# A change to a kernel

A Trainium2 kernel in raw Bass. Each change is traced through the code before it is run; then its result is given, and at the end why.

## The inputs

The reference program's inputs, by name, type and shape:

~~~text
L0_attn_inputs: float32 [4, 2048, 256]
L0_attn_rotation_params: float32 [16, 16]
L0_attn_entangle_params: float32 [16, 16]
L0_ffn_W_r: float32 [256, 256]
L0_ffn_W_k: float32 [256, 256]
L0_ffn_W_v: float32 [256, 256]
L0_ffn_mu_r: float32 [256]
L0_ffn_mu_k: float32 [256]
L1_attn_wq: float32 [256, 256]
L1_attn_wk: float32 [256, 256]
L1_attn_wv: float32 [256, 256]
L1_attn_w1: float32 [1024, 256]
L1_attn_b1: float32 [1024]
L1_attn_w2: float32 [256, 1024]
L1_attn_b2: float32 [256]
L1_attn_g1: float32 [256]
L1_attn_be1: float32 [256]
L1_attn_g2: float32 [256]
L1_attn_be2: float32 [256]
L1_ffn_w_gate: int32 [768, 256]
L1_ffn_w_up: int32 [768, 256]
L1_ffn_w_down: int32 [256, 768]
~~~

## The kernel

This version passes the check below. Parts that the changes do not touch are left out, as marked.

~~~python
import concourse.bass as bass
from concourse import mybir
from concourse.alu_op_type import AluOpType as ALU
from contextlib import ExitStack
F32, FP16, I32 = mybir.dt.float32, mybir.dt.float16, mybir.dt.int32
ACT = mybir.ActivationFunctionType
AX = mybir.AxisListType
P = 128
B, T, C = 4, 2048, 256
EPS = 1e-5
H, D = 16, 16
NHD = B * H
BB = T // P
NB = B * BB
BANK = 512
QC = T // BANK
GH = P // D
GROUPS = NHD // GH
# ... lines 19 to 24 left out
STRIP = 64
# ... lines 26 to 28 left out
COPIES = (0, STRIP)
# ... lines 30 to 40 left out
N = 512
NC = B * T // N
CB = T // N
K4 = N // P
KC = C // P
F1, F2 = 1024, 768
M1, M2 = F1 // P, F2 // P
HG, DG = 4, 32
# ... lines 49 to 58 left out
FLOAT_COLS = sum(k * n for _, k, n in FLOAT_WEIGHTS)
INT_COLS = sum(k * n for _, k, n in INT_WEIGHTS)
EARLY = 4
PART_GAP = 3
FRONT_FIRST = 17
PERIOD = 18
PIECES = {0: ("turn_n0", 0), 1: ("turn_n1", 0), 2: ("k0", 1), 3: ("k1", 1), 4: ("mix_r0", 0), 5: ("mix_r1", 0), 6: ("mix_k0", 0), 7: ("mix_k1", 0), 8: ("v0", 1),
          9: ("val0", 0), 10: ("val1", 0), 11: ("v1", 1), 12: ("kv", 1), 13: ("q0", 1), 14: ("q1", 1), 16: ("turn_u0", 0), 17: ("turn_u1", 0)}
LOAD_IN, IN0, IN1, IN2 = 14, 15, 16, 17
LEAD = max(0, CB + 1 - EARLY)
FIRST_STEP, LAST_STEP = IN0 - PERIOD, EARLY * PERIOD + IN2 + 1
def front_at(head):
    return (2, 10) if head // GH + 1 == GROUPS or head % 2 else (2,)
def piece_of(step):
    name, lag = PIECES.get(step % PERIOD, (None, 0))
# ... lines 74 to 97 left out
    def __init__(self, eng, sem, base=0):
        self.eng, self.sem, self.base, self.n = eng, sem, base, 0
# ... lines 100 to 106 left out
        self.wait()
def slot_of(at):
    at %= GH * HALVES
# ... lines 110 to 116 stand in the diff
        xs = sb("xs", [P, XBUFS * BB, C])
        result = sb("result", [P, 2, BB, D])
        identb = sb("identb", [P, P], FP16)
        neghalf = sb("neghalf", [P, BB])
        rot_row, ent_row = sb("rot_row", [P, C]), sb("ent_row", [P, C])
# ... lines 122 to 129 left out
        widest_weight = sb("widest_weight", [P, 2])
# ... lines 131 to 137 left out
        sums = sb("sums", [P, BANK])
        recip = sb("recip", [P, QC, QC])
        chunk_max, neg_max = sb("chunk_max", [P, BB, QC]), sb("neg_max", [P, BB])
        max_split = sb("max_split", [P, BB, P], FP16)
# ... lines 142 to 148 stand in the diff
        fr_kact, fr_qc = fr_xr, flat(fr_q).rearrange("p (k n) -> p k n", k=KC)
        fr_norms = ("attn", "x1", "f", "x2")
        fr_stats = sb("fr_stats", [P, K4, 6])
# ... lines 152 to 156 left out
        ps = ctx.enter_context(nc.psum_tensor("ps", [P, 8, BANK], F32))
# ... lines 158 to 161 left out
        rot_loaded, weights_loaded, weights_ready, widest_weight_ready = sem("rot_loaded"), sem("weights_loaded"), sem("weights_ready"), sem("widest_weight_ready")
# ... lines 163 to 197 left out
        def _(sp):
# ... lines 199 to 208 left out
            def first_queries(r):
# ... lines 210 to 214 left out
                sp.sem_inc(waited, 1)
# ... lines 216 to 218 left out
            def load_operands(head, group, e):
                buf = e % 2
                if head == 1:
                    sp.wait_ge(keys_stored, ROUNDS * 16)
                    sp.sem_inc(waited, 1)
                if e == 0 and group > 0:
                    sp.wait_ge(split_stored, (group + 1) * ROUNDS * 16)
                    sp.sem_inc(waited, 1)
# ... lines 227 to 234 left out
            def load_weights():
                sp.dma_start(weight_mem[:, 0:FLOAT_COLS], floats).then_inc(weights_loaded, 16)
                sp.dma_start(weight_mem[:, FLOAT_COLS:].bitcast(I32), ints).then_inc(weights_loaded, 16)
                sp.dma_start(row_mem[:, :, :].rearrange("p a c -> p (a c)"), rows.partition_broadcast(P)).then_inc(weights_loaded, 16)
            heads_v = heads_out.rearrange("(b h) p (q n) -> b q p h n", b=B, q=CB)
            x_v = x_in.rearrange("b (q k p) c -> (b q) p k c", q=CB, p=P)
            def load_front(c):
# ... lines 242 to 248 left out
                sp.dma_start(fr_x[:, :, :], x_v[c]).then_inc(layer_sem("x0_loaded"), 16)
            def front(step):
                c, at = step // PERIOD, step % PERIOD
                if 0 <= c < EARLY and at == 12:
                    sp.wait_ge(layer_sem("x2_done"), c + 1)
                    sp.dma_start(x2_dram[c], flat(fr_x)).then_inc(layer_sem("x2_stored"), 16)
# ... lines 255 to 261 stand in the diff
                    sp.dma_start(q_dram[c - 2], flat(fr_q)).then_inc(layer_sem("q_stored"), 16)
            def store_result(head, buf):
                sp.wait_ge(result_read, head + 2)
                sp.dma_start(heads_out[bass.ds(head, 1)].rearrange("a p n -> p (a n)"),
# ... lines 266 to 296 left out
            for stored in (layer_sem("x2_stored"), layer_sem("n2_stored"), layer_sem("q_stored")):
                sp.wait_ge(stored, 16 * EARLY)
        @block.gpsimd
        def _(pool):
# ... lines 301 to 311 left out
            def widest_of(unit):
                pool.wait_ge(bound_ready, unit + 1)
                pool.partition_all_reduce(widest[:, 1, :], widest[:, 0, :], P, bass.bass_isa.ReduceOp.max).then_inc(widest_ready, 1)
# ... lines 315 to 321 stand in the diff
            for quarter in range(QUARTERS):
                inverse_std(quarter)
# ... lines 324 to 327 left out
            for head in range(NHD):
# ... lines 329 to 332 left out
                    inverse_std(norm_here(group, e))
                if bounds_here(group, e) is not None and bounds_here(group, e)[1]:
# ... lines 335 to 342 stand in the diff
            pe.sem_inc(probs_free, PROBS)
            pe.sem_inc(acc_free, 1)
            pe.sem_inc(max_free, 1)
            pe.sem_inc(result_read, 1)
# ... lines 347 to 351 left out
            def half_scores(i, slot, buf):
                j, half = i // 2, i % 2
                for n in range(2):
                    q0 = half * T // 2 + n * BANK
                    rows = slice(COPIES[n], COPIES[n] + STRIP)
# ... lines 357 to 359 left out
            def general_scores(head, group, e):
# ... lines 361 to 363 left out
                pe.sem_inc(waited, 1)
# ... lines 365 to 407 left out
                    src, ready = (fr_a, layer_sem("n1_done")) if stage[5] == "n" else (fr_u, layer_sem("u_done"))
# ... lines 409 to 539 left out
                    act.wait_ge(layer_sem("k_low"), c)
                    nc.scalar.activation(flat(fr_k), flat(fr_k), ACT.Exp).then_inc(layer_sem("k_exp_done"), 1)
                if at == 16 and 0 <= c - 1 < EARLY:
                    act.wait_ge(layer_sem("q_low"), c)
# ... lines 544 to 583 left out
        def _(dve):
# ... lines 585 to 724 left out
            def rows_of_fc(e):
                w1 = W["w1"]
# ... lines 727 to 795 left out
            def front_chain(step):
# ... lines 797 to 799 left out
                if at == 1 and 0 <= c < EARLY:
# ... lines 801 to 809 left out
                    dve.sem_inc(layer_sem("mixed"), 1)
# ... lines 811 to 814 left out
                if at == 8 and 0 <= c - 1 < EARLY:
                    dve.wait_ge(layer_sem("k_exp_done"), c)
                    fch.link(V.tensor_tensor(flat(fr_k), flat(fr_k), flat(fr_q), ALU.add))
                    dve.sem_inc(layer_sem("k_feat_done"), 1)
                if at == 10 and 0 <= c < EARLY:
                    front_stats("f", blk(fr_a), c, TWICE ** 2 * EPS)
                if at == 11 and 0 <= c < EARLY:
                    fch.link(front_apply("f", blk(fr_a), blk(fr_a), c))
                    fch.link(V.tensor_tensor(flat(fr_x), flat(fr_x), flat(fr_a), ALU.add))
                    dve.sem_inc(layer_sem("x2_done"), 1)
                    front_stats("x2", blk(fr_x), c)
                if at == 12 and 0 <= c < EARLY:
                    fch.link(front_apply("x2", blk(fr_a), blk(fr_x), c))
                    dve.sem_inc(layer_sem("n2_done"), 1)
                    fch.link(V.tensor_tensor(fr_ve_n2[:, :], fr_rstd["x2"][:, :], fr_rstd["x2"][:, :], ALU.mult))
                    fch.link(V.tensor_tensor(fr_ve_n2[:, :], fr_ve_n2[:, :], fr_mv["x2"][:, :, 1], ALU.mult))
                    V.tensor_scalar(fr_ve_n2[:, :], fr_ve_n2[:, :], EPS, None, ALU.add).then_inc(layer_sem("ve_n2"), 1)
                if at == 13 and 0 <= c < EARLY:
                    dve.wait_ge(layer_sem("rstd_n2"), c + 1)
                    for k in range(K4):
                        ins = V.scalar_tensor_tensor(fr_u[:, k, :], fr_a[:, k, :], fr_rstd_n2[:, k:k + 1], W["g1"], ALU.mult, ALU.mult)
                    fch.link(ins)
                    fch.link(V.tensor_tensor(fr_u, fr_u, W["be1"].unsqueeze(1).broadcast_to([P, K4, C]), ALU.add))
                    dve.sem_inc(layer_sem("u_done"), 1)
                if at == 17 and 0 <= c - 1 < EARLY:
                    dve.wait_ge(layer_sem("q_exp_done"), c)
# ... lines 841 to 847 stand in the diff
                    front_stats("attn", attn_blk, n)
                if at == IN1:
                    fch.link(front_apply("attn", attn_blk, attn_blk, n))
                    dve.wait_ge(layer_sem("x0_loaded"), 16 * (n + 1))
                    fch.link(V.tensor_tensor(fr_x[:, :, :].rearrange("p k (h d) -> p k h d", h=H), fr_x[:, :, :].rearrange("p k (h d) -> p k h d", h=H),
                                             fr_attn.rearrange("p h k d -> p k h d"), ALU.add))
                    front_stats("x1", blk(fr_x), n)
                if at == IN2:
                    fch.link(front_apply("x1", blk(fr_a), blk(fr_x), n))
                    dve.sem_inc(layer_sem("n1_done"), 1)
# ... lines 858 to 871 left out
            def first_half(head):
# ... lines 873 to 893 left out
                if last_group and e == 1:
                    dve.wait_ge(weights_loaded, 48)
                    here = weight_mem[:, FLOAT_COLS:]
# ... lines 897 to 942 left out
                        unit_of_heads(unit, True)
                    second_half(NHD - 1, False)
# ... lines 945 to 952 stand in the diff
STREAM = {stage: stream for stream, stages in STAGES.items() for stage in stages.split()}
PE_ORDER = {
    "fill": "mix uT k mix_r q mix_k val v kv".split(),
    "all": "fc0 mix fc1 uT fc2 fc3 mix_k nT mix_r val up0 up1 proj0 up2 up3 proj1 msg proj2 up4 up5 proj3 v k yT down0 down1 down2 kv q down3".split(),
    "thin": "mix uT msg q v mix_k mix_r val k yT kv".split(),
    "drain": "fc0 fc1 fc2 fc3 nT proj0 proj1 up0 up1 up2 up3 msg proj2 up4 up5 proj3 yT down0 down1 down2 down3".split()}
# ... lines 959 to 970 stand in the diff
    "all": "b2 x4 ffn f in0 x2 n2 msg in1 o".split(),
# ... lines 972 to 981 stand in the diff
def phase_of(streams):
    first, last = set("012"), set("lmabc")
    if "0" in streams and set("012lm") >= set(streams):
        return "thin"
    return "drain" if first.isdisjoint(streams) else "fill" if last.isdisjoint(streams) else "all"
def run(eng, orders, stages):
    def once(it, first, streams):
# ... lines 989 to 1000 left out
        for stage in orders[phase]:
            if stage in stages and STREAM[stage] in streams:
                stages[stage](it - SHIFT[STREAM[stage]], counter(stage))
    for first, end, streams in loops():
        if end - first == 1:
            once(first, first, streams)
# ... lines 1007 to 1020 stand in the diff
        k_feat = tok("k_feat")
        v_ones = sb("v_ones", [P, K4, KC, KVW])
        kv_diag = sb("kv_diag", [P, KC, MSGW])
        q_in = chan("q_in")
        n2_in, x3, y, o, x2_in, x4, n4, x4_kept, y_out = (tok(n) for n in ("n2_in", "x3", "y", "o", "x2_in", "x4", "n4", "x4_kept", "y_out"))
        yT, n4T = chan("yT"), chan("n4T")
# ... lines 1027 to 1034 left out
        w1_parts = w1_flat.bitcast(FP16).rearrange("p (s k f) -> p s k f", s=2, k=KC)
        w1_full = gated[:, :, :].rearrange("p a n -> p (a n)")[:, 0:KC * F1]
# ... lines 1037 to 1043 left out
        keep = sb("keep", [P, NC + 1])
        neghalf = sb("neghalf_k4", [P, K4])
        one_minus_mu = sb("one_minus_mu", [P, 2, KC])
        ps = ctx.enter_context(nc.psum_tensor("layers_ps", [P, 8, BANK], F32))
        banks = lambda a, n: ps[:, a:a + n, :]
        wide = lambda a, n: ps[:, a:a + n, :].rearrange("p a n -> p (a n)")
# ... lines 1050 to 1054 left out
        def _(sp):
# ... lines 1056 to 1059 left out
            def load_in(c, past):
                sp.wait_ge(sem("x1_done"), c)
                sp.dma_start(attn[:, :, :, :].rearrange("p h k d -> p h (k d)"),
                             heads_v[bass.ds(c // CB, 1), bass.ds(c % CB, 1)].rearrange("a b p h n -> p (a b h) n")).then_inc(sem("attn_loaded"), 16)
                sp.dma_start(x0[:, :, :], x_v[bass.ds(c, 1)].rearrange("a p k c -> p (a k) c")).then_inc(sem("x0_loaded"), 16)
            def load_msg(c, past):
                sp.wait_ge(sem("msg_mm"), c * K4)
                sp.wait_ge(sem("q_stored"), c * 16 + 16)
                sp.dma_start(flat(q_in), slab(q_dram, c)).then_inc(sem("q_loaded"), 16)
                sp.wait_ge(sem("x3_done"), c)
                sp.wait_ge(sem("n2_stored"), c * 16 + 16)
                sp.dma_start(flat(n2_in), slab(n2_dram, c)).then_inc(sem("n2_loaded"), 16)
            def load_x2(c, past):
                sp.wait_ge(sem("x4_done"), c)
                sp.wait_ge(sem("x2_stored"), c * 16 + 16)
                sp.dma_start(flat(x2_in), slab(x2_dram, c)).then_inc(sem("x2_loaded"), 16)
            def store_x2(c, past):
                sp.wait_ge(sem("x2_done"), c + 1)
                sp.dma_start(slab(x2_dram, c), flat(x2)).then_inc(sem("x2_stored"), 16)
            def store_n2(c, past):
                sp.wait_ge(sem("n2_done"), c + 1)
                sp.dma_start(slab(n2_dram, c), flat(n2)).then_inc(sem("n2_stored"), 16)
            def store_q(c, past):
                sp.wait_ge(sem("q_done"), c + 1)
                sp.dma_start(slab(q_dram, c), flat(q)).then_inc(sem("q_stored"), 16)
            def store_out(c, past):
                sp.wait_ge(sem("y_done"), c + 1)
                sp.dma_start(out_v[bass.ds(c, 1)].rearrange("a p k c -> p (a k) c"), y_out[:, :, :]).then_inc(sem("stored"), 16)
# ... lines 1088 to 1091 left out
        def _(pool):
# ... lines 1093 to 1099 left out
            def n2(c, past):
                pool.wait_ge(sem("ve_n2"), c + 1)
                pool.tensor_tensor(rstd_n2[:, :], ve_n2[:, :], neghalf[:, :], ALU.pow).then_inc(sem("rstd_n2"), 1)
            def add_b2(c, past):
# ... lines 1104 to 1112 stand in the diff
        @block.tensor
        def _(pe):
            def turn(src, done):
                for k in range(K4):
                    for h in range(KC):
                        last = nc.tensor.transpose(ps[:, h, k * P:(k + 1) * P], src[:, k, h * P:(h + 1) * P], ident[:, :])
# ... lines 1119 to 1156 left out
            def mix(c, past):
                pe.wait_ge(sem("n1_done"), c + 1)
                free_01(past)
                turn(n1, "mix_mm")
            def mix_r(c, past):
# ... lines 1162 to 1166 left out
            def mix_k(c, past):
                pe.wait_ge(sem("mixed"), c + 1)
                free_23(past)
                for i in range(KC):
                    last = chan_out(ps[:, 2 + i, :], W["wk"], i, xk)
                last.then_inc(sem("k_mm"), 1)
            def val(c, past):
                pe.wait_ge(sem("k_act_done"), c + 1)
                free_23(past)
                for k in range(K4):
                    last = tok_out(blocks(2)[:, k, :], k_act, k, W["wv"])
                last.then_inc(sem("val_mm"), 1)
            def turn_u(c, past):
                pe.wait_ge(sem("u_done"), c + 1)
                free_01(past)
                turn(u, "uT_mm")
            def attn_k(c, past):
                pe.wait_ge(sem("uT_done"), c + 1)
# ... lines 1185 to 1187 left out
                last.then_inc(sem("k2_mm"), 1)
            def attn_v(c, past):
# ... lines 1190 to 1193 left out
                last.then_inc(sem("v2_mm"), 1)
            def attn_q(c, past):
# ... lines 1196 to 1199 left out
                last.then_inc(sem("q_mm"), 1)
            def kv(c, past):
                pe.wait_ge(sem("v_read"), c + 1)
                free_23(past)
                for g in range(KC):
                    for k in range(K4):
# ... lines 1206 to 1211 stand in the diff
                free_23(past)
                free_45(past)
                for k in range(K4):
                    for g in range(KC):
                        last = nc.tensor.matmul(ps[:, MSG_BANKS[k], g * MSGW:(g + 1) * MSGW], q_in[:, g, k * P:(k + 1) * P], kv_diag[:, g, :], start=True, stop=True)
                    last.then_inc(sem("msg_mm"), 1)
            def turn_y(c, past):
                pe.wait_ge(sem("y_in_done"), c + 1)
                free_01(past)
                turn(y, "yT_mm")
# ... lines 1222 to 1228 stand in the diff
                    for i in range(part * M1 // 4, (part + 1) * M1 // 4):
                        if i >= 2:
                            pe.wait_ge(sem("gelu_done"), c * M1 + i - 1)
                        for w, y, k in products:
                            last = nc.tensor.matmul(ps[:, 6 + i % 2, :], w1_parts[:, w, k, i * P:(i + 1) * P], yT16[:, y, k, :],
# ... lines 1234 to 1236 left out
            def proj(k):
                def f(c, past):
                    pe.wait_ge(sem("gelu_done"), c * M1 + M1)
                    tok_out(blocks(6)[:, k, :], hT, k, W["w2"], M1).then_inc(sem("proj_mm"), 1)
                return f
            def turn_n4(c, past):
                pe.wait_ge(sem("n4_done"), c + 1)
                free_01(past)
                turn(n4, "nT_mm")
# ... lines 1246 to 1251 stand in the diff
                    for i, (w, done) in enumerate((("wg", "gate_mm"), ("wu", "up_mm"))):
                        if exact16:
                            for p in range(2):
                                for k in range(KC):
                                    last = nc.tensor.matmul(ps[:, a + i, :], W16[w][:, k, m * P:(m + 1) * P], n4T16[:, p, k, :],
# ... lines 1257 to 1261 left out
            def down(blk, exact16):
                def f(c, past):
                    if blk == 0:
                        pe.wait_ge(sem("gated_done" if exact16 else "up_read"), c * M2 + M2)
# ... lines 1266 to 1272 left out
                    else:
                        last = tok_out(dst, gated, blk, W["wd"], M2)
                    last.then_inc(sem("down_mm"), 1)
                return f
            def program(exact16):
                run(pe, PE_ORDER, {"mix": mix, "mix_r": mix_r, "mix_k": mix_k, "val": val, "uT": turn_u, "k": attn_k, "v": attn_v, "q": attn_q, "kv": kv, "msg": msg,
# ... lines 1279 to 1293 stand in the diff
        @block.scalar
        def _(act):
            A = nc.scalar.activation
            def mix(c, past):
                act.wait_ge(sem("mix_mm"), c + 1)
                act.wait_ge(sem("carried"), c + 1)
                A(n1T[:, :, 1:N + 1], banks(0, 2), ACT.Copy).then_inc(sem("n1T_done"), 1)
                act.wait_ge(sem("n1T_done"), c + 1)
                act.wait_ge(sem("k_mm"), c)
                act.wait_ge(sem("r_mm"), c)
                for dst, i in ((xk, 1), (xr, 0)):
                    for h in range(KC):
                        A(dst[:, h, :], n1T[:, h, 0:N], ACT.Copy, scale=one_minus_mu[:, i, h:h + 1]).then_inc(sem("mix_step"), 1)
            def mix_r(c, past):
                act.wait_ge(sem("r_mm"), c + 1)
                act.wait_ge(sem("x2_done"), c)
                A(flat(r_gate), wide(4, 2), ACT.Tanh, scale=0.5).then_inc(sem("r_read"), 1)
            def mix_k(c, past):
                act.wait_ge(sem("k_mm"), c + 1)
                act.wait_ge(sem("val_mm"), c)
                A(k_act[:, :, :], banks(2, 2), ACT.Relu).then_inc(sem("k_read"), 1)
                act.wait_ge(sem("k_read"), c + 1)
                A(k_act[:, :, :], k_act[:, :, :], ACT.Square).then_inc(sem("k_act_done"), 1)
            def turn_u(c, past):
                act.wait_ge(sem("uT_mm"), c + 1)
                act.wait_ge(sem("q_mm"), c)
# ... lines 1320 to 1322 left out
            def k_low(c, past):
                act.wait_ge(sem("k2_mm"), c + 1)
                act.wait_ge(sem("kv_mm"), c)
                A(k_feat[:, :, :], blocks(2), ACT.Relu, scale=-1.0).then_inc(sem("k_low"), 1)
            def q_low(c, past):
                act.wait_ge(sem("q_mm"), c + 1)
                act.wait_ge(sem("q_stored"), c * 16)
                A(q[:, :, :], banks(0, 2), ACT.Relu, scale=-1.0).then_inc(sem("q_low"), 1)
            def attn_v(c, past):
                act.wait_ge(sem("v2_mm"), c + 1)
                act.wait_ge(sem("kv_mm"), c)
                A(v_ones[:, :, :, 0:P], blocks(4).rearrange("p k (g n) -> p k g n", g=KC), ACT.Copy).then_inc(sem("v_read"), 1)
            def k_exp(c, past):
                act.wait_ge(sem("k_low"), c + 1)
                A(k_feat[:, :, :], k_feat[:, :, :], ACT.Exp, scale=-1.0).then_inc(sem("k_exp_done"), 1)
            def q_exp(c, past):
                act.wait_ge(sem("q_low"), c + 1)
                A(q[:, :, :], q[:, :, :], ACT.Exp, scale=-1.0).then_inc(sem("q_exp_done"), 1)
            def turn_y(c, past):
                act.wait_ge(sem("yT_mm"), c + 1)
                act.wait_ge(sem("fc_mm"), c * M1)
                A(yT16[:, 0, :, :], banks(0, 2), ACT.Copy, scale=NORM_SCALE).then_inc(sem("yT_high"), 1)
            def fc(part):
                def f(c, past):
                    if part == 0:
                        act.wait_ge(sem("proj_mm"), c * K4)
                    for i in range(part * M1 // 4, (part + 1) * M1 // 4):
                        act.wait_ge(sem("fc_mm"), c * M1 + i + 1)
                        A(hT[:, i, :], ps[:, 6 + i % 2, :], ACT.Gelu, scale=fc_scale[:, i:i + 1], bias=W["b1"][:, 0, i:i + 1]).then_inc(sem("gelu_done"), 1)
                return f
            def turn_n4(exact16):
                def f(c, past):
                    act.wait_ge(sem("nT_mm"), c + 1)
                    act.wait_ge(sem("up_mm"), c * M2)
                    if exact16:
                        A(n4T16[:, 0, :, :], banks(0, 2), ACT.Copy, scale=NORM_SCALE).then_inc(sem("n4_high"), 1)
                    else:
                        A(n4T[:, :, :], banks(0, 2), ACT.Copy).then_inc(sem("n4T_done"), 1)
                return f
            def keep_x1(c, past):
# ... lines 1363 to 1368 stand in the diff
                A(x4_kept[:, :, :], x4[:, :, :], ACT.Copy).then_inc(sem("x4_kept"), 1)
            def up(m, exact16):
                def f(c, past):
                    act.wait_ge(sem("gate_mm"), c * M2 + m + 1)
                    act.wait_ge(sem("gated_done" if exact16 else "up_read"), c * M2 + max(m - 1, 0))
                    A(gate[:, m % 2, :], ps[:, up_bank(m), :], ACT.Silu, scale=DEQUANT / NORM_SCALE if exact16 else DEQUANT).then_inc(sem("silu_done"), 1)
                return f
            def high(m):
                def f(c, past):
                    act.wait_ge(sem("up_read"), c * M2 + m + 1)
                    if m == 0:
                        act.wait_ge(sem("down_mm"), c * K4)
# ... lines 1381 to 1400 stand in the diff
        @block.vector
        def _(dve):
# ... lines 1403 to 1414 left out
            V.memset(keep[:, NC:NC + 1], 0.0).then_inc(sem("carried"), 1)
            def norm_stats(l, src, c, eps=EPS):
# ... lines 1417 to 1420 left out
                dve.sem_inc(sem("waited"), 1)
# ... lines 1422 to 1435 left out
            def in1(c, past):
                norm_apply("attn", attn_blk, attn_blk, c).then_inc(sem("attn_normed"), 1)
                dve.wait_ge(sem("attn_normed"), c + 1)
                dve.wait_ge(sem("x0_loaded"), c * 16 + 16)
                dve.wait_ge(sem("x1_kept"), c)
                V.tensor_tensor(x1[:, :, :].rearrange("p k (h d) -> p k h d", h=H), x0[:, :, :].rearrange("p k (h d) -> p k h d", h=H),
                                attn[:, :, :, :].rearrange("p h k d -> p k h d"), ALU.add).then_inc(sem("x1_done"), 1)
                dve.wait_ge(sem("x1_done"), c + 1)
                norm_stats("x1", blk(x1), c)
            def in2(c, past):
                dve.wait_ge(sem("mix_mm"), c)
                norm_apply("x1", blk(n1), blk(x1), c).then_inc(sem("n1_done"), 1)
            def mix(c, past):
                pairs = ((xk, "mu_k", 1), (xr, "mu_r", 0))
                dve.wait_ge(sem("mix_step"), (c + 1) * 2 * KC)
# ... lines 1451 to 1455 left out
                V.tensor_scalar(n1T[:, :, 0:1], n1T[:, :, N:N + 1], keep[:, bass.ds(c + 1, 1)], None, ALU.mult).then_inc(sem("carried"), 1)
            def f_layer(c, past):
                dve.wait_ge(sem("val_mm"), c + 1)
                dve.wait_ge(sem("r_read"), c + 1)
                V.scalar_tensor_tensor(flat(f), flat(r_gate), 1.0, wide(2, 2), ALU.add, ALU.mult).then_inc(sem("f_done"), 1)
                dve.wait_ge(sem("f_done"), c + 1)
                norm_stats("f", blk(f), c, TWICE ** 2 * EPS)
            def x2_layer(c, past):
                ch = Chain(dve, sem("x2_step"), c)
                dve.wait_ge(sem("x2_stored"), c * 16)
                ch.link(norm_apply("f", blk(x2), blk(f), c))
                dve.wait_ge(sem("x1_kept"), c + 1)
                V.tensor_tensor(x2[:, :, :], x1_kept[:, :, :], x2[:, :, :], ALU.add).then_inc(sem("x2_done"), 1)
                dve.wait_ge(sem("x2_done"), c + 1)
                norm_stats("x2", blk(x2), c)
            def n2_layer(c, past):
                ch = Chain(dve, sem("n2_step"), c * 2)
                dve.wait_ge(sem("n2_stored"), c * 16)
                norm_apply("x2", blk(n2), blk(x2), c).then_inc(sem("n2_done"), 1)
                ch.link(V.tensor_tensor(ve_n2[:, :], rstd["x2"][:, :], rstd["x2"][:, :], ALU.mult))
                ch.link(V.tensor_tensor(ve_n2[:, :], ve_n2[:, :], mv["x2"][:, :, 1], ALU.mult))
                V.tensor_scalar(ve_n2[:, :], ve_n2[:, :], EPS, None, ALU.add).then_inc(sem("ve_n2"), 1)
            def u_layer(c, past):
                dve.wait_ge(sem("n2_done"), c + 1)
                dve.wait_ge(sem("rstd_n2"), c + 1)
                dve.wait_ge(sem("uT_mm"), c)
# ... lines 1482 to 1487 stand in the diff
            def q_features(c, past):
                dve.wait_ge(sem("q_exp_done"), c + 1)
                V.scalar_tensor_tensor(flat(q), wide(0, 2), 0.0, flat(q), ALU.max, ALU.add).then_inc(sem("q_done"), 1)
            def kv(c, past):
                dve.wait_ge(sem("kv_mm"), c + 1)
                slot = kv_sums[:, bass.ds(c // CB, 1), :].rearrange("p a n -> p (a n)")
                V.scalar_tensor_tensor(slot, slot, keep[:, bass.ds(c, 1)], ps[:, 2, 0:KC * KVW], ALU.mult, ALU.add).then_inc(sem("kv_done"), 1)
                dve.wait_ge(sem("kv_done"), c + 1)
            def diag(c, past):
                dve.wait_ge(sem("msg_mm"), c * K4)
                for h in range(HG):
                    rows = slice(h * DG, (h + 1) * DG)
# ... lines 1500 to 1503 left out
            def msg(c, past):
# ... lines 1505 to 1521 left out
            def y_in(c, past):
                dve.wait_ge(sem("yT_mm"), c)
                norm_apply("x3", blk(y), blk(x3), c).then_inc(sem("y_in_done"), 1)
            def y_low(c, past):
# ... lines 1526 to 1545 left out
            def n4_low(c, past):
                dve.wait_ge(sem("n4_high"), c + 1)
                V.scalar_tensor_tensor(n4T16[:, 1, :, :].rearrange("p a n -> p (a n)"), wide(0, 2), NORM_SCALE, n4T16[:, 0, :, :].rearrange("p a n -> p (a n)"),
                                       ALU.mult, ALU.subtract).then_inc(sem("n4T_done"), 1)
# ... lines 1550 to 1559 left out
            def low(m):
                def f(c, past):
                    dve.wait_ge(sem("gated_high"), c * M2 + m + 1)
                    V.tensor_tensor(gated16[:, 1, m, :], gate[:, m % 2, :], gated16[:, 0, m, :], ALU.subtract).then_inc(sem("gated_done"), 1)
# ... lines 1564 to 1570 left out
            def finish(c, past):
                dve.wait_ge(sem("stored"), c * 16)
                norm_apply("ffn", blk(y_out), ffn_blk, c).then_inc(sem("ffn_read"), 1)
                dve.wait_ge(sem("ffn_read"), c + 1)
                dve.wait_ge(sem("x4_kept"), c + 1)
# ... lines 1576 to 1582 stand in the diff
                    stages |= {"n4_low": n4_low, **{f"low{m}": low(m) for m in range(M2)}}
                run(dve, DVE_ORDER, stages)
            is_narrow = dve.value_load(narrow[0:1, 0:1], min_val=0, max_val=1)
            with dve.If(is_narrow > 0):
# ... lines 1587 to 1589 left out
def transformer(nc, x, rot, ent, floats, ints, rows, out):
    with ExitStack() as ctx:
        sb = lambda n, s: ctx.enter_context(nc.sbuf_tensor(n, s, F32))
        sems = {}
        def layer_sem(n):
            if n not in sems:
                sems[n] = ctx.enter_context(nc.semaphore(n))
            return sems[n]
# ... lines 1598 to 1603 stand in the diff
        heads_dram = nc.dram_tensor("heads_dram", [NHD, P, BB * D], F32, kind="Internal").ap()
        W, at = {}, 0
        for name, k, n in FLOAT_WEIGHTS + INT_WEIGHTS:
            W[name] = weight_mem[:, at:at + k * n].rearrange("p (k n) -> p k n", k=k)
            at += k * n
        for i, name in enumerate(ROWS):
            W[name] = row_mem[:, i, :]
        int_weights = weight_mem[:, FLOAT_COLS:]
        W16, at = {"all": int_weights.bitcast(FP16)[:, 0:INT_COLS]}, 0
        for name, k, n in INT_WEIGHTS:
# ... lines 1614 to 1621 stand in the diff
    from concourse.bass_utils import run_bass_kernel_spmd
    def on_partitions(w):
        k = w.shape[0] // P
# ... lines 1625 to 1645 left out
~~~

## The check

Each version is built for the chip and then run in the instruction-level simulator with its race detector on. The run must end, and the outputs must be finite and agree with the reference within bounds. A version can fail by a data race, a semaphore race, a deadlock, NaN or inf, wrong values, a read of memory that it has not written, or a refusal by the build. The simulator fills memory that was never written with NaN and refuses most reads of bytes that still belong to an earlier tile.

## Change 1, to the kernel above

~~~diff
--- before.py
+++ after.py
@@ -110,7 +110,7 @@
     return 1 if at == GH * HALVES - 1 else at % SLOTS
 def last_use(at):
     return max(g for g in range(at) if slot_of(g) == slot_of(at))
-def softmax_attention(nc, x_in, rot, ent, floats, ints, rows, weight_mem, row_mem, narrow, fc_scale, ident, heads_out, W, x2_dram, n2_dram, q_dram, kv_sums, layer_sem):
+def softmax_attention(nc, x_in, rot, ent, floats, ints, rows, weight_mem, row_mem, narrow, fc_scale, ident, fr_a, fr_x, heads_out, W, x2_dram, n2_dram, q_dram, kv_sums, layer_sem):
     with ExitStack() as ctx:
         sb = lambda n, s, d=F32: ctx.enter_context(nc.sbuf_tensor(n, s, d))
         sem = lambda n: ctx.enter_context(nc.semaphore(n))
@@ -142,7 +142,7 @@
         tok = lambda n: sb(n, [P, K4, C])
         chan = lambda n: sb(n, [P, KC, N])
         flat = lambda t: t[:, :, :].rearrange("p a b -> p (a b)")
-        fr_a, fr_x, fr_n1T, fr_xr, fr_xk = tok("fr_a"), tok("fr_x"), sb("fr_n1T", [P, KC, N + 1]), chan("fr_xr"), chan("fr_xk")
+        fr_n1T, fr_xr, fr_xk = sb("fr_n1T", [P, KC, N + 1]), chan("fr_xr"), chan("fr_xk")
         fr_uT, fr_k, fr_v, fr_q = chan("fr_uT"), tok("fr_k"), sb("fr_v", [P, K4, KC, KVW]), tok("fr_q")
         fr_attn = flat(fr_a).rearrange("p (h k d) -> p h k d", h=H, k=K4)
         fr_u = flat(fr_xk).rearrange("p (k c) -> p k c", k=K4)
@@ -255,7 +255,7 @@
                 if 0 <= c < EARLY and at == 13:
                     sp.wait_ge(layer_sem("n2_done"), c + 1)
                     sp.dma_start(n2_dram[c], flat(fr_a)).then_inc(layer_sem("n2_stored"), 16)
-                if c + 1 < EARLY and (at == LOAD_IN or step == FIRST_STEP):
+                if c + 1 <= EARLY and (at == LOAD_IN or step == FIRST_STEP):
                     load_front(c + 1)
                 if 0 <= c - 2 < EARLY and at == 0:
                     sp.wait_ge(layer_sem("q_done"), c - 1)
@@ -315,7 +315,7 @@
             def front(step):
                 c, at = step // PERIOD, step % PERIOD
                 for here, lag, l in ((10, 0, "f"), (11, 0, "x2"), (12, 0, "n2"), (IN0, -1, "attn"), (IN1, -1, "x1")):
-                    if at == here and 0 <= c - lag < EARLY:
+                    if at == here and 0 <= c - lag < (EARLY + 1 if lag else EARLY):
                         pool.wait_ge(layer_sem("ve_" + l), c - lag + 1)
                         ve, rstd = (fr_ve_n2, fr_rstd_n2) if l == "n2" else (fr_ve[l], fr_rstd[l])
                         pool.tensor_tensor(rstd[:, :], ve[:, :], neghalf[:, 0:K4], ALU.pow).then_inc(layer_sem("rstd_" + l), 1)
@@ -335,8 +335,9 @@
                     widest_of(unit_of(bounds_here(group, e)[0] * GH))
                 for step in steps_in(head, GENERAL_AT, BB):
                     front(step)
-            pool.wait_ge(weights_ready, 2)
-            pool.partition_all_reduce(widest_weight[:, 1:2], widest_weight[:, 0:1], P, bass.bass_isa.ReduceOp.max).then_inc(widest_weight_ready, 1)
+                if group + 1 == GROUPS and e == 1:
+                    pool.wait_ge(weights_ready, 2)
+                    pool.partition_all_reduce(widest_weight[:, 1:2], widest_weight[:, 0:1], P, bass.bass_isa.ReduceOp.max).then_inc(widest_weight_ready, 1)
         @block.tensor
         def _(pe):
             pe.wait_ge(consts, 2)
@@ -841,7 +842,7 @@
                     fch.link(V.tensor_tensor(flat(fr_q), flat(fr_q), flat(fr_k), ALU.add))
                     dve.sem_inc(layer_sem("q_done"), 1)
                 n = c + 1
-                if not 0 <= n < EARLY:
+                if not 0 <= n <= EARLY:
                     return
                 if at == IN0:
                     dve.wait_ge(layer_sem("attn_loaded"), 16 * (n + 1))
@@ -945,8 +946,8 @@
             units_from(0)
             dve.wait_ge(weights_ready, 3)
 SHIFT = {"0": -EARLY, "1": 1 - EARLY, "2": 2 - EARLY, "l": LEAD, "m": LEAD + 1, "a": LEAD + 2, "b": LEAD + 3, "c": LEAD + 4}
-FIRST_CHUNK = {stream: EARLY if stream in "012" else 0 for stream in SHIFT}
-STAGES = {"0": "load_in in0 in1 in2 keep_x1", "1": "mix mix_r mix_k val f x2 n2 u", "2": "uT k k_low k_feat v q q_low q_feat kv", "l": "load_msg diag", "m": "msg y yT y_low",
+FIRST_CHUNK = {stream: EARLY + 1 if stream == "0" else EARLY if stream in "12" else 0 for stream in SHIFT}
+STAGES = {"0": "load_in in0 in1 in2 keep_x1 w1", "1": "mix mix_r mix_k val f x2 n2 u", "2": "uT k k_low k_feat v q q_low q_feat kv w1_low", "l": "load_msg diag", "m": "msg y yT y_low",
           "a": "load_x2 b2 fc0 fc1 fc2 fc3 proj0 proj1 proj2 proj3 o",
           "b": "x4 n4 nT n4_low keep up0 up1 up2 up3 up4 up5 high0 high1 high2 high3 high4 high5 low0 low1 low2 low3 low4 low5 down0 down1 down2 down3",
           "c": "ffn out"}
@@ -959,12 +960,12 @@
 ACT_ORDER = {
     "fill": "mix uT k_low k mix_r mix_k q_low q v keep_x1".split(),
     "all": "fc0 mix fc1 fc2 uT mix_k fc3 nT mix_r up0 high0 up1 high1 up2 up3 high2 high3 keep up4 up5 high4 v high5 k_low k yT keep_x1 q_low q".split(),
-    "thin": "mix uT q_low v mix_k mix_r q k_low k yT keep_x1".split(),
+    "thin": "mix uT q_low v mix_k mix_r q k_low k yT keep_x1 w1".split(),
     "drain": "fc0 fc1 fc2 fc3 nT up0 up1 high0 high1 up2 up3 high2 high3 up4 up5 high4 high5 keep yT".split()}
 DVE_ORDER = {
     "fill": "mix in0 k_feat in1 q_feat f in2 x2 kv n2 u".split(),
     "all": "x4 b2 mix ffn n4 out in0 n4_low f up0 up1 x2 low0 low1 up2 up3 msg low2 up4 n2 low3 up5 low4 y low5 o u k_feat y_low in1 kv diag in2 q_feat".split(),
-    "thin": "mix msg in0 in1 q_feat f y x2 k_feat y_low in2 n2 kv diag u".split(),
+    "thin": "mix msg in0 in1 q_feat f y x2 k_feat y_low in2 n2 kv diag u w1_low".split(),
     "drain": "x4 n4 ffn n4_low out up0 b2 up1 low0 low1 up2 up3 low2 low3 msg up4 up5 y diag low4 low5 y_low o".split()}
 POOL_ORDER = {
     "fill": "in0 in1 f x2 n2".split(),
@@ -972,10 +973,10 @@
     "thin": "msg in0 f in1 x2 n2".split(),
     "drain": "x4 ffn b2 msg o".split()}
 SP_ORDER = dict.fromkeys(PE_ORDER, "load_in load_msg load_x2 x2 n2 q_feat out".split())
-UNCOUNTED = [(name, count) for count, names in (
-    (1, "mix_mm k_mm val_mm uT_mm k2_mm v2_mm q_mm kv_mm n1T_done k_read x1_kept attn_normed x1_done carried f_done x2_step kv_done"),
-    (2, "stats_attn stats_x1 stats_f stats_x2 n2_step"),
-    (2 * KC, "mix_step")) for name in names.split()]
+UNCOUNTED = [(name, count * chunks) for chunks, count, names in (
+    (EARLY, 1, "mix_mm k_mm val_mm uT_mm k2_mm v2_mm q_mm kv_mm n1T_done k_read x1_kept carried f_done x2_step kv_done"),
+    (EARLY, 2, "stats_f stats_x2 n2_step"), (EARLY, 2 * KC, "mix_step"),
+    (EARLY + 1, 1, "x1_done attn_normed"), (EARLY + 1, 2, "stats_attn stats_x1")) for name in names.split()]
 def loops():
     cuts = sorted({shift + n for s, shift in SHIFT.items() for n in (FIRST_CHUNK[s], FIRST_CHUNK[s] + 1, NC)})
     return [(a, b, [s for s, shift in SHIFT.items() if shift + FIRST_CHUNK[s] <= a < shift + NC]) for a, b in zip(cuts, cuts[1:])]
@@ -1007,14 +1008,15 @@
         else:
             with eng.Fori(first, end) as it:
                 once(it, first, streams)
-def later_layers(nc, heads_in, x_in, W, W16, int_weights, narrow, fc_scale, ident, x2_dram, n2_dram, q_dram, kv_sums, sem, out):
+def later_layers(nc, heads_in, x_in, W, W16, int_weights, narrow, fc_scale, ident, fr_a, fr_x, x2_dram, n2_dram, q_dram, kv_sums, sem, out):
     with ExitStack() as ctx:
         sb = lambda n, s, d=F32: ctx.enter_context(nc.sbuf_tensor(n, s, d))
         tok = lambda n: sb(n, [P, K4, C])
         chan = lambda n: sb(n, [P, KC, N])
         flat = lambda t: t[:, :, :].rearrange("p a b -> p (a b)")
         attn = sb("attn", [P, H, K4, D])
-        x0, x1, n1, x2, n2, r_gate, u, x1_kept = (tok(n) for n in ("x0", "x1", "n1", "x2", "n2", "r_gate", "u", "x1_kept"))
+        x0, x2, n2, r_gate, u, x1_kept = (tok(n) for n in ("x0", "x2", "n2", "r_gate", "u", "x1_kept"))
+        x1, n1 = fr_x, fr_a
         f = r_gate
         n1T = sb("n1T", [P, KC, N + 1])
         xr, xk, k_act, uT, q = (chan(n) for n in ("xr", "xk", "k_act", "uT", "q"))
@@ -1104,9 +1106,6 @@
                 pool.wait_ge(sem("x3_done"), c + 1)
                 pool.wait_ge(sem("o_normed"), c)
                 pool.tensor_tensor(o[:, :, :], x3[:, :, :], W["b2"].unsqueeze(1).broadcast_to([P, K4, C]), ALU.add).then_inc(sem("x3_b2_done"), 1)
-            pool.wait_ge(sem("w1_step"), 3)
-            pool.tensor_tensor(w1_parts[:, 1, :, :].rearrange("p k f -> p (k f)"), w1_full, w1_parts[:, 0, :, :].rearrange("p k f -> p (k f)"),
-                               ALU.subtract).then_inc(sem("w1_step"), 1)
             stages = {"in0": inverse_std("attn"), "in1": inverse_std("x1"), "f": inverse_std("f"), "x2": inverse_std("x2"), "n2": n2, "msg": inverse_std("x3"), "b2": add_b2,
                       "o": inverse_std("o"), "x4": inverse_std("x4"), "ffn": inverse_std("ffn")}
             run(pool, POOL_ORDER, stages)
@@ -1206,6 +1205,13 @@
                         last = nc.tensor.matmul(ps[:, 2, g * KVW:(g + 1) * KVW], k_feat[:, k, g * P:(g + 1) * P], v_ones[:, k, g, :],
                                                 start=(k == 0), stop=(k == K4 - 1))
                 last.then_inc(sem("kv_mm"), 1)
+                if isinstance(c, int) and EARLY <= c < EARLY + KC:
+                    turn_w1(c - EARLY)
+            def turn_w1(h):
+                pe.wait_ge(sem("w1_step"), 2 * h)
+                for m in range(M1):
+                    last = nc.tensor.transpose(ps[:, 6 + m // 4, m % 4 * P:(m % 4 + 1) * P], W["w1"][:, m, h * P:(h + 1) * P], ident[:, :])
+                last.then_inc(sem("w1_step"), 1)
             def msg(c, past):
                 pe.wait_ge(sem("q_loaded"), c * 16 + 16)
                 pe.wait_ge(sem("kv_diag_done"), c + 1)
@@ -1222,7 +1228,7 @@
             def fc(part):
                 def f(c, past):
                     if part == 0:
-                        pe.wait_ge(sem("w1_step"), 4)
+                        pe.wait_ge(sem("w1_step"), 6)
                         pe.wait_ge(sem("yT_done"), c + 1)
                         free_67(past)
                     products = [(w, y, k) for w, y in ((0, 0), (1, 0), (0, 1)) for k in range(KC)]
@@ -1246,6 +1252,8 @@
             def up(m, exact16):
                 def f(c, past):
                     if m == 0:
+                        if exact16:
+                            pe.wait_ge(sem("w16_ready"), 2)
                         pe.wait_ge(sem("n4T_done"), c + 1)
                     free_23(past) if m % 2 else free_45(past)
                     a = up_bank(m)
@@ -1279,15 +1287,9 @@
                                    "yT": turn_y, **{f"fc{i}": fc(i) for i in range(4)}, **{f"proj{k}": proj(k) for k in range(K4)}, "nT": turn_n4,
                                    **{f"down{k}": down(k, exact16) for k in range(K4)}, **{f"up{m}": up(m, exact16) for m in range(M2)}})
             for name, count in UNCOUNTED:
-                pe.sem_inc(sem(name), count * EARLY)
-            for h in range(KC):
-                for m in range(M1):
-                    last = nc.tensor.transpose(ps[:, 2 * h + m // 4, m % 4 * P:(m % 4 + 1) * P], W["w1"][:, m, h * P:(h + 1) * P], ident[:, :])
-            last.then_inc(sem("w1_step"), 1)
-            pe.wait_ge(sem("w1_step"), 3)
+                pe.sem_inc(sem(name), count)
             is_narrow = pe.value_load(narrow[0:1, 0:1], min_val=0, max_val=1)
             with pe.If(is_narrow > 0):
-                pe.wait_ge(sem("w16_ready"), 2)
                 program(True)
             with pe.Else():
                 program(False)
@@ -1363,6 +1365,11 @@
                 act.wait_ge(sem("x1_done"), c + 1)
                 act.wait_ge(sem("x2_done"), c)
                 A(x1_kept[:, :, :], x1[:, :, :], ACT.Copy).then_inc(sem("x1_kept"), 1)
+            def first_uses(c, exact16):
+                if isinstance(c, int) and EARLY < c <= EARLY + KC:
+                    split_w1(c - EARLY - 1)
+                    if exact16 and c == EARLY + 1:
+                        whole_weights()
             def keep_x4(c, past):
                 act.wait_ge(sem("x4_done"), c + 1)
                 act.wait_ge(sem("y_done"), c)
@@ -1381,20 +1388,27 @@
                     A(gated16[:, 0, m, :], gate[:, m % 2, :], ACT.Copy).then_inc(sem("gated_high"), 1)
                 return f
             def program(exact16):
-                stages = {"mix": mix, "mix_r": mix_r, "mix_k": mix_k, "uT": turn_u, "v": attn_v, "k_low": k_low, "k": k_exp, "q_low": q_low, "q": q_exp, "keep_x1": keep_x1, "keep": keep_x4, "yT": turn_y,
+                stages = {"mix": mix, "mix_r": mix_r, "mix_k": mix_k, "uT": turn_u, "v": attn_v, "k_low": k_low, "k": k_exp, "q_low": q_low, "q": q_exp, "keep_x1": keep_x1, "w1": lambda c, past: first_uses(c, exact16), "keep": keep_x4, "yT": turn_y,
                           **{f"fc{i}": fc(i) for i in range(4)}, "nT": turn_n4(exact16), **{f"up{m}": up(m, exact16) for m in range(M2)}}
                 if exact16:
                     stages |= {f"high{m}": high(m) for m in range(M2)}
                 run(act, ACT_ORDER, stages)
-            act.wait_ge(sem("w1_step"), 1)
-            A(w1_full.rearrange("p (a n) -> p a n", n=BANK), banks(0, 4), ACT.Copy).then_inc(sem("w1_step"), 1)
-            A(w1_parts[:, 0, :, :].rearrange("p k f -> p (k f)"), wide(0, 4), ACT.Copy).then_inc(sem("w1_step"), 1)
-            is_narrow = act.value_load(narrow[0:1, 0:1], min_val=0, max_val=1)
-            with act.If(is_narrow > 0):
+            act.wait_ge(sem("n1_done"), EARLY + 1)
+            act.wait_ge(sem("x1_done"), EARLY + 1)
+            A(x1_kept[:, :, :], x1[:, :, :], ACT.Copy).then_inc(sem("x1_kept"), 1)
+            def split_w1(h):
+                act.wait_ge(sem("w1_step"), 2 * h + 1)
+                A(w1_full[:, h * F1:(h + 1) * F1].rearrange("p (a n) -> p a n", n=BANK), banks(6, 2), ACT.Copy).then_inc(sem("w1_step"), 1)
+                if h == KC - 1:
+                    act.wait_ge(sem("w1_step"), 2 * KC)
+                    A(w1_parts[:, 0, :, :].rearrange("p k f -> p (k f)"), w1_full, ACT.Copy).then_inc(sem("w1_step"), 1)
+            def whole_weights():
                 A(hT16, int_weights, ACT.Copy).then_inc(sem("w16_ready"), 1)
                 act.wait_ge(sem("w16_ready"), 1)
                 A(W16["all"], hT16, ACT.Copy).then_inc(sem("w16_ready"), 1)
                 act.wait_ge(sem("w16_ready"), 2)
+            is_narrow = act.value_load(narrow[0:1, 0:1], min_val=0, max_val=1)
+            with act.If(is_narrow > 0):
                 program(True)
             with act.Else():
                 program(False)
@@ -1482,6 +1496,11 @@
                 for k in range(K4):
                     ins = V.tensor_scalar(u[:, k, :], n2[:, k, :], rstd_n2[:, k:k + 1], None, ALU.mult)
                 ins.then_inc(sem("u_done"), 1)
+            def w1_low(c, past):
+                if isinstance(c, int) and c == EARLY + KC - 1:
+                    dve.wait_ge(sem("w1_step"), 2 * KC + 1)
+                    V.tensor_tensor(w1_parts[:, 1, :, :].rearrange("p k f -> p (k f)"), w1_full, w1_parts[:, 0, :, :].rearrange("p k f -> p (k f)"),
+                                    ALU.subtract).then_inc(sem("w1_step"), 1)
             def k_features(c, past):
                 dve.wait_ge(sem("k_exp_done"), c + 1)
                 V.scalar_tensor_tensor(flat(k_feat), wide(2, 2), 0.0, flat(k_feat), ALU.max, ALU.add).then_inc(sem("k_feat_done"), 1)
@@ -1576,7 +1595,7 @@
                 V.tensor_tensor(y_out[:, :, :], y_out[:, :, :], x4_kept[:, :, :], ALU.add).then_inc(sem("y_done"), 1)
             def program(exact16):
                 stages = {"in0": in0, "in1": in1, "in2": in2, "mix": mix, "f": f_layer, "x2": x2_layer, "n2": n2_layer, "u": u_layer,
-                          "k_feat": k_features, "q_feat": q_features, "kv": kv, "diag": diag, "msg": msg, "y": y_in, "y_low": y_low,
+                          "k_feat": k_features, "w1_low": w1_low, "q_feat": q_features, "kv": kv, "diag": diag, "msg": msg, "y": y_in, "y_low": y_low,
                           "o": o_layer, "x4": x4_layer, "n4": n4_layer, "ffn": ffn_stats(exact16), "out": finish,
                           **{f"up{m}": up(m, exact16) for m in range(M2)}}
                 if exact16:
@@ -1598,6 +1617,7 @@
         weight_mem = sb("weight_mem", [P, FLOAT_COLS + INT_COLS])
         row_mem = sb("row_mem", [P, len(ROWS), C])
         ident = sb("ident", [P, P])
+        fr_a, fr_x = sb("fr_a", [P, K4, C]), sb("fr_x", [P, K4, C])
         kv_sums = sb("kv_sums", [P, B, KC * KVW])
         narrow = ctx.enter_context(nc.sbuf_tensor("narrow", [P, 1], I32))
         fc_scale = sb("fc_scale", [P, M1])
@@ -1614,8 +1634,8 @@
             W16[name] = W16["all"][:, at:at + k * n].rearrange("p (k n) -> p k n", k=k)
             at += k * n
         x2_dram, n2_dram, q_dram = (nc.dram_tensor(n, [NC, P, K4 * C], F32, kind="Internal").ap() for n in ("x2_dram", "n2_dram", "q_dram"))
-        softmax_attention(nc, x, rot, ent, floats, ints, rows, weight_mem, row_mem, narrow, fc_scale, ident, heads_dram, W, x2_dram, n2_dram, q_dram, kv_sums, layer_sem)
-        later_layers(nc, heads_dram, x, W, W16, int_weights, narrow, fc_scale, ident, x2_dram, n2_dram, q_dram, kv_sums, layer_sem, out)
+        softmax_attention(nc, x, rot, ent, floats, ints, rows, weight_mem, row_mem, narrow, fc_scale, ident, fr_a, fr_x, heads_dram, W, x2_dram, n2_dram, q_dram, kv_sums, layer_sem)
+        later_layers(nc, heads_dram, x, W, W16, int_weights, narrow, fc_scale, ident, fr_a, fr_x, x2_dram, n2_dram, q_dram, kv_sums, layer_sem, out)
 def kernel(**inputs):
     import numpy as np
     import concourse.bacc as bacc
~~~

### Trace

1. The hunks, in order.
 - `softmax_attention` takes `fr_a` and `fr_x` as arguments, and the local `tok` allocations go.
 - SP `front`: `load_front` runs up to chunk 4.
 - Pool `front`: chunk 4 is included for `attn` and `x1`. The all-reduce of `widest_weight` moves under `group + 1 == GROUPS and e == 1`.
 - DVE `front_chain`: `n <= EARLY`.
 - `FIRST_CHUNK["0"]` becomes 5. Stage `w1` joins stream 0 and `w1_low` joins stream 2. Both names are appended to "thin" only.
 - `UNCOUNTED`: `x1_done`, `attn_normed`, `stats_attn` and `stats_x1` count 5 chunks.
 - `later_layers`: `x1, n1 = fr_x, fr_a`.
 - Pool loses the subtraction into `w1_parts[:, 1]`.
 - PE: `turn_w1` is called in `kv`, writing banks 6 and 7; `fc` waits for `w1_step` 6; the `w16_ready` wait moves into `up`; the prologue transposes go.
 - ACT: a prologue copy into `x1_kept`, plus `split_w1` and `whole_weights` called from stage `w1`.
 - DVE: `w1_low`. The top level allocates and passes `fr_a` and `fr_x`.

2. The trips. `T = 2048` and `N = 512` give `CB = 4` and `NC = 16`. With `EARLY = 4`, `LEAD = max(0, 4 + 1 - 4) = 1`. `SHIFT` is 0:-4, 1:-3, 2:-2, l:1, m:2, a:3, b:4, c:5. The first trips are 0: -4+5 = 1; 1: -3+4 = 1; 2: -2+4 = 2; l: 1; m: 2; a: 3; b: 4; c: 5. The cuts are 1, 2, 3, 4, 5, 6, 12, 13, 14, 17 to 21. Trip 1 has streams 0, 1, l. Trip 2 has 0, 1, 2, l, m. Trip 3 adds a. Each of trips 1 to 5 is one long, so `c` is a Python int there; trips 6 to 11 are a `Fori`.

3. The phases. `phase_of` gives "thin" only if `"0" in streams and set("012lm") >= set(streams)`. Trips 1 and 2 are thin. Trip 3 holds stream a, so the subset test fails; neither `first` nor `last` is disjoint from it, so trip 3 is "all". The last trips, 14 onward, are "drain".

4. The front's fifth chunk. `c + 1 <= EARLY and (at == LOAD_IN ...)` fires for c = 3 at step 3*18+14 = 68; IN0 to IN2 are steps 69 to 71, below `LAST_STEP = 4*18+17+1 = 90`. Is `fr_a` still being stored? The n2 store of chunk 3 is issued at step 67; the waits inside `load_front` are left out. The DVE increments `n1_done` a fifth time in `if at == IN2`. Pool's test `EARLY + 1 if lag else EARLY` lets in `attn` and `x1` with lag -1 and keeps `f`, `x2` and `n2` at 4, so it matches the DVE's range. No fault appears in the printed lines.

5. The handover of `x1` and `n1`. Trip 1 runs `in1` for c = 5, which waits `x1_kept` for 5. PE supplies 4 (`EARLY, 1`) and the ACT prologue supplies 1 after `act.wait_ge(sem("n1_done"), EARLY + 1)`. Can the DVE overwrite `x1` before that copy? Its write of `fr_x` follows `dve.wait_ge(sem("x1_kept"), c)` with c = 5, which needs both. `in2` for c = 5 waits `mix_mm` for 5, that is 4 from PE's increments and one from `turn(n1, "mix_mm")` on chunk 4. Closed by those two waits. `load_in` for c = 5 waits `x1_done` for 5, which PE increments by 5.

6. Counting `w1_step`. The producers are two `turn_w1` (+1 each), the two `split_w1` copies (+1 each), the high part (+1) and `w1_low` (+1): 6. `fc` waits for 6, so every producer has to run before the first `fc0` gets through. The question is where each is issued.

7. ACT's trips for `w1`. In stream 0, c = it + 4. `EARLY < c <= EARLY + KC` with `KC = 2` is c = 5, 6, thus trips 1 and 2, both thin, where `w1` stands last. So `split_w1(0)` is the last ACT work of trip 1 and waits `w1_step` for 1.

8. PE's trips for `turn_w1`. `kv` is in stream 2, c = it + 2. `EARLY <= c < EARLY + KC` is c = 4, 5, thus trips 2 and 3. Trip 1 has no stream 2, and the removed prologue transposes no longer feed `w1_step`. `turn_w1(0)` comes at the end of trip 2's `kv`, which begins with `pe.wait_ge(sem("v_read"), c + 1)`, a wait for 5.

9. Who raises `v_read` to 5? `attn_v` with c = 4 does, on ACT, in trip 2. The front covers chunks 0 to 3 for this part: `v_read` is not in `UNCOUNTED`, so the four early counts must come from the front's pieces, whose lines are left out. With a count of 4, ACT sits in trip 1 at `act.wait_ge(sem("w1_step"), 2 * h + 1)` for h = 0 and never reaches trip 2. PE in trip 2 needs ACT's trip 2 output well before `kv`: the thin order puts `uT` and then the stages fed by `uT_done` ahead of it. ACT waits for PE's `kv`, and PE waits for ACT's later work. The cycle closes in trips 1 and 2.

10. Does the finding depend on the hidden early count of `v_read`? A second cycle uses printed lines alone. `turn_w1(1)` needs c = 5, so trip 3, which runs PE's "all" order: `fc0 mix fc1 uT ... v k yT down0 down1 down2 kv q down3`. Stream a starts there with c = 0, so `fc0` is first and executes `pe.wait_ge(sem("w1_step"), 6)`. At that point at most `turn_w1(0)` and its split have raised the semaphore, a value of 2. The third increment stands later in PE's own stream, behind that wait. The Trainium skill's overview states that each engine has its own instruction stream and program counter and synchronizes through semaphores; nothing lets `kv` overtake the blocked wait. PE stops for ever.

11. `w1_low` on DVE. Its test is `c == EARLY + KC - 1`, c = 5, trip 3. Trip 3 runs `DVE_ORDER["all"]`, which lacks `w1_low`; in trip 2, where the name is present, c = 4. So the sixth increment is never emitted, and `fc0`'s wait for 6 could not be met even if the transposes came in time: the maximum is 5.

12. Remaining places. `whole_weights` runs at c = 5 on ACT after `split_w1(0)`, so behind the same blocked wait; the wait for `w16_ready` in `up` starts with stream b in trip 4 and is never reached. `turn_w1` writes banks 6 and 7; stream a's `fc` is their other user there and stays blocked, so no bank conflict comes earlier. The ACT copy reads four-byte PSUM data into SBUF, which is legal for that engine. The conditional all-reduce in Pool depends on head-loop lines that are left out; `weights_ready` is fed from `first_half`, also left out, and no fault can be drawn from it. SBUF: two 4 KiB tiles move from both phases to the outer scope, so growth per phase is nil.

13. Weighing. Three stops agree: ACT waits in trip 1 for a transpose issued in trip 2 behind ACT's own later work; PE waits in trip 3 at `fc0` for a transpose it issues later itself; and the last `w1_step` increment is never emitted. The first is met earliest; the second and third are certain on every schedule. No race or refusal is shown by the printed lines to come before them. The forecast is a hang.

Verdict before the run: it deadlocks (chance of passing: 3 in 100).

### Result

The version deadlocked.

~~~text
DeadlockException: Deadlock detected!
simulate(): machine quiescent with 19 timeline(s) still parked — deadlock:
  core 0 I-100589: parked on SemWait { wait: SyncWait { sync_type: semaphore, id: 182, ant_name: Some("msg_mm"), wait_mode: sem_ge_imm, wait_value: Some(4), wait_reg: None }, receive_overhead_ns: 0 }
  core 0 I-100854: parked on SemWait { wait: SyncWait { sync_type: semaphore, id: 191, ant_name: Some("ve_x3"), wait_mode: sem_ge_imm, wait_value: Some(1), wait_reg: None }, receive_overhead_ns: 35 }
  core 0 I-101138: parked on SemWait { wait: SyncWait { sync_type: semaphore, id: 209, ant_name: Some("n1T_done"), wait_mode: sem_ge_imm, wait_value: Some(6), wait_reg: None }, receive_overhead_ns: 12 }
  core 0 I-107545: parked on SemWait { wait: SyncWait { sync_type: semaphore, id: 227, ant_name: Some("w1_step"), wait_mode: sem_ge_imm, wait_value: Some(1), wait_reg: None }, receive_overhead_ns: 8 }
[cut]
~~~

## Trying a fix

Steps 8 to 11 found it. The parked `w1_step` wait for 1 is ACT's `split_w1(0)` in trip 1; `kv` first runs in trip 2. Moving `turn_w1` to `val`, which runs c = 4, 5 in trips 1, 2, and `w1_low` to c = 4 supplies six before `fc0`.

~~~diff
--- before.py
+++ after.py
@@ -1176,4 +1176,6 @@
                     last = tok_out(blocks(2)[:, k, :], k_act, k, W["wv"])
                 last.then_inc(sem("val_mm"), 1)
+                if isinstance(c, int) and EARLY <= c < EARLY + KC:
+                    turn_w1(c - EARLY)
             def turn_u(c, past):
                 pe.wait_ge(sem("u_done"), c + 1)
@@ -1206,6 +1208,4 @@
                                                 start=(k == 0), stop=(k == K4 - 1))
                 last.then_inc(sem("kv_mm"), 1)
-                if isinstance(c, int) and EARLY <= c < EARLY + KC:
-                    turn_w1(c - EARLY)
             def turn_w1(h):
                 pe.wait_ge(sem("w1_step"), 2 * h)
@@ -1498,5 +1498,5 @@
                 ins.then_inc(sem("u_done"), 1)
             def w1_low(c, past):
-                if isinstance(c, int) and c == EARLY + KC - 1:
+                if isinstance(c, int) and c == EARLY:
                     dve.wait_ge(sem("w1_step"), 2 * KC + 1)
                     V.tensor_tensor(w1_parts[:, 1, :, :].rearrange("p k f -> p (k f)"), w1_full, w1_parts[:, 0, :, :].rearrange("p k f -> p (k f)"),
~~~

In trip 1 `val` raises `w1_step` to 1 and ACT to 2. In trip 2 `val` gives 3, ACT 4 and 5, and `w1_low` 6, before trip 3's `fc0`. No wait among these needs later work of its own engine, and banks 6 and 7 have no other printed user before `fc0`. The remaining risk is a second fault in the five-chunk handover, or a left-out alias of `gated` or `hT` that is now live in the thin trips. Chance of passing: 84 in 100.

The patched version passed the check.

The run confirms that the three hunks together pass the check; it was not run on a chip. The patch cures the fault: PE now issues each transpose in the trip in which ACT waits for it, both transposes and the sixth increment now come before `fc0`, and the handover of `fr_a` and `fr_x` stands whole. It gives up no part of the change. Neither the move into `val` nor the new test in `w1_low` was run alone, so neither is proven apart from the other.

## Why change 1 failed

The rule, from the code and the Trainium skill's overview, is that each engine runs its own instruction stream and meets the others only through semaphores. An engine may not wait for an increment that another issues behind work needing this engine's later output. In the first kernel, PE's prologue transposes raised `w1_step` before any trip. A chip would hang too: the Trainium skill's page on debugging hangs lists unsatisfiable semaphore waits.

The trace in hindsight. The trace's forecast was right, and steps 7 to 9 decided it. Step 7 is false in "the last ACT work of trip 1" where `exact16` holds: `whole_weights` follows `split_w1(0)` there, which changes nothing in the cycle.

Step 12 is false in "stream a's `fc` is their other user there": `proj` also writes `blocks(6)`.

Step 13 misleads where it sets the first stop apart from "the second and third" as "certain on every schedule": the first cycle follows from program order and is equally certain, and it halts the engines before trip 3, where the other two would act.

Step 9's early count of `v_read` rested on left-out lines, though the cycle does not need it.

Steps 10 and 11 hold by the printed lines, but no run reached those stops. The patched version has neither.

To carry over. When one-time work moves from a prologue into pipelined stages, convert each producer's and consumer's chunk number to its trip, and check that the phase order of that trip contains the stage and that no engine waits for an increment issued behind its own later work.
